# A change to a kernel

A Trainium2 kernel in raw Bass. Each change is traced through the code before it is run; then its result is given, and at the end why.

## The inputs

From the reference program:

~~~python
kernel_name = 'mk_dlrm_tower_d1_rec_r8_2fca9b'
~~~

The reference program's inputs, by name, type and shape:

~~~text
dense_ctx: float32 [512, 16]
ids: int32 [512, 32]
tbl_0: float32 [12500, 256]
tbl_1: float32 [1000, 256]
tbl_2: float32 [1000, 256]
tbl_3: float32 [1250, 256]
tbl_4: float32 [12500, 256]
tbl_5: float32 [12500, 256]
tbl_6: float32 [12500, 256]
tbl_7: float32 [1000, 256]
tbl_8: float32 [12500, 256]
tbl_9: float32 [1000, 256]
tbl_10: float32 [1250, 256]
tbl_11: float32 [1250, 256]
tbl_12: float32 [1000, 256]
tbl_13: float32 [1250, 256]
tbl_14: float32 [1000, 256]
tbl_15: float32 [1000, 256]
tbl_16: float32 [12500, 256]
tbl_17: float32 [1250, 256]
tbl_18: float32 [12500, 256]
tbl_19: float32 [1250, 256]
tbl_20: float32 [12500, 256]
tbl_21: float32 [1250, 256]
tbl_22: float32 [1250, 256]
tbl_23: float32 [1000, 256]
tbl_24: float32 [1000, 256]
tbl_25: float32 [1250, 256]
tbl_26: float32 [1250, 256]
tbl_27: float32 [1250, 256]
tbl_28: float32 [1250, 256]
tbl_29: float32 [1250, 256]
tbl_30: float32 [1000, 256]
tbl_31: float32 [1000, 256]
W_top1: float32 [512, 512]
b_top1: float32 [512]
W_top2: float32 [512, 256]
b_top2: float32 [256]
W_top3: float32 [256, 1]
~~~

## The kernel

This version passes the check below. Lines that stand in the diff are not repeated here, as marked.

~~~python
from contextlib import ExitStack
import concourse.bass as bass
from concourse import mybir
F32 = mybir.dt.float32
I32 = mybir.dt.int32
U8 = mybir.dt.uint8
ALU = mybir.AluOpType
ACT = mybir.ActivationFunctionType
P = 128
FIELDS = 32
QUADS = P // FIELDS
BATCH = 512
DIM = 256
CHUNKS = DIM // P
GROUPS = BATCH // QUADS
SLOTS = FIELDS // QUADS
H1 = 512
H2 = 256
N1 = H1 // P
# ... lines 20 to 61 stand in the diff
        def psum(name, shape):
            return ctx.enter_context(nc.psum_tensor(name, shape, F32))
        def sem(name):
            return ctx.enter_context(nc.semaphore(name))
        ids_sb = sb("ids_sb", [P, 2, FETCHES], I32)
        idx = sb("idx", [P, FETCHES], I32)
        ident = sb("ident", [P, P])
        rows = sb("rows", [P, RING, DIM])
# ... lines 70 to 83 stand in the diff
        vec_sb = sb("vec_sb", [P, N1 + 2 * N2])
        h1 = sb("h1", [P, N1, BLOCK])
        h2 = sb("h2", [P, N2, BLOCK])
        y_row = sb("y_row", [1, BATCH])
        single_u8 = single_rows[:].bitcast(U8)
        tables_u8 = tables.rearrange("r d -> (r d)").bitcast(U8)
# ... lines 90 to 107 stand in the diff
        vec_loaded = sem("vec_loaded")
        idx_ready = sem("idx_ready")
        row_summed = sem("row_summed")
        row_at_ready = sem("row_at_ready")
        ident_zeroed = sem("ident_zeroed")
        ident_ready = sem("ident_ready")
        numbered = sem("numbered")
# ... lines 115 to 127 stand in the diff
        z_dve = sem("z_dve")
        z_act = sem("z_act")
        h1_done = sem("h1_done")
        h1_act = sem("h1_act")
        h1_dve = sem("h1_dve")
        h2_done = sem("h2_done")
        h2_act = sem("h2_act")
        h2_dve = sem("h2_dve")
        y_done = sem("y_done")
# ... lines 137 to 159 stand in the diff
                skip_runtime_bounds_check_because="each DMA checks its own address against the table's end")
            for n, start in enumerate(starts):
# ... lines 162 to 172 stand in the diff
            sp.dma_start(ids_sb[:], ids).then_inc(ids_loaded, 16)
            sp.dma_start(single_sb[:], single_ids).then_inc(single_loaded, 16)
            sp.wait_ge(row_at_ready, 1)
            for lo in range(0, SP_ROWS, LOAD):
                for _ in fetch_rows(sp, mybir.EngineType.SP, lo, min(lo + LOAD, SP_ROWS)):
                    pass
            sp.wait_ge(y_copied, BLOCKS)
            sp.dma_start(y.rearrange("b o -> o b"), y_row[:]).then_inc(y_stored, 16)
            sp.wait_ge(y_stored, 16)
        @block.gpsimd
        def _(pool):
            nc.gpsimd.iota(hot_number_i[:], pattern=[[1, HOT_CHUNKS]], base=0,
                           channel_multiplier=HOT_CHUNKS).then_inc(numbered, 1)
            nc.gpsimd.memset(ident[:], 0.0).then_inc(ident_zeroed, 1)
            pool.wait_ge(ident_zeroed, 1)
            nc.gpsimd.affine_select(out=ident[:], in_=ident[:], compare_op=ALU.not_equal, fill=1.0,
                                    base=0, pattern=[[-1, P]], channel_multiplier=1).then_inc(ident_ready, 1)
            pool.wait_ge(idx_ready, 1)
            for n, fetch in enumerate(GATHERED):
                if n == RING:
                    pool.wait_ge(idx_ready, 2)
                if n >= RING:
                    pool.wait_ge(transposed, GATHERED[n - RING] + 1)
                pool.indirect_dma_start(rows[:, n % RING, :], None, tables,
                                        bass.IndirectOffsetOnAxis(idx[:, fetch:fetch + 1], 0)
# ... lines 198 to 282 stand in the diff
                pe.wait_ge(h2_dve, b + 1)
                for m in reversed(range(N2)):
                    if m == 0:
                        pe.wait_ge(h2_act, b + 1)
                    last = nc.tensor.matmul(y_ps, w3[:, m:m + 1], h2[:, m, :],
# ... lines 288 to 324 stand in the diff
            for lo, hi in ((0, RING + 1), (RING + 1, FETCHES)):
                nc.vector.tensor_tensor(idx[:, lo:hi], ids_sb[:, 0, lo:hi], ids_sb[:, 1, lo:hi],
                                        ALU.add).then_inc(idx_ready, 1)
            dve.wait_ge(single_loaded, 16)
            nc.vector.tensor_tensor(row_at[:], single_sb[:, 0, :], single_sb[:, 1, :],
                                    ALU.add).then_inc(row_summed, 1)
            dve.wait_ge(row_summed, 1)
# ... lines 332 to 357 stand in the diff
                                        ALU.add, ALU.max).then_inc(h1_dve, 1)
            def h2_relu(b):
                dve.wait_ge(h2_done, N2 * b + 2)
                nc.vector.tensor_scalar(h2[:, 1, :], h2_ps[1], b2[:, 1:2], 0.0,
                                        ALU.add, ALU.max).then_inc(h2_dve, 1)
# ... lines 363 to 388 stand in the diff
            h2_relu(b)
# ... lines 390 to 424 stand in the diff
                                          min(lo + LOAD, SP_ROWS + ACT_ROWS))
            rows_left = all_rows()
            def some_rows(pair):
                if pair in ACT_ROW_PAIRS:
                    if pair == ACT_ROW_PAIRS[0]:
# ... lines 430 to 490 stand in the diff
    import numpy as np
    import concourse.bacc as bacc
    from concourse.bass_utils import run_bass_kernel_spmd
# ... lines 494 to 518 stand in the diff
    }
    nc = bacc.Bacc("TRN2", target_bir_lowering=False, num_devices=1)
    args = [nc.dram_tensor(name, x.shape, mybir.dt.from_np(x.dtype), kind="ExternalInput").ap()
            for name, x in arrays.items()]
    y = nc.dram_tensor("y", (BATCH, 1), F32, kind="ExternalOutput").ap()
    tower_kernel(nc, *args, y)
    run = run_bass_kernel_spmd(nc, [arrays], core_ids=[0])
    return run.results[0]["y"]
~~~

## The check

Each version is built for the chip and then run in the instruction-level simulator with its race detector on. The run must end, and the outputs must be finite and agree with the reference within bounds. A version can fail by a data race, a semaphore race, a deadlock, NaN or inf, wrong values, a read of memory that it has not written, or a refusal by the build. The simulator fills memory that was never written with NaN and refuses most reads of bytes that still belong to an earlier tile.

## Change 1, to the kernel above

~~~diff
--- before.py
+++ after.py
@@ -20,42 +20,89 @@
 N2 = H2 // P
 DENSE = 16
 ROW_BYTES = DIM * 4
-LOOKED_UP = FIELDS - 1
-HOT_CHUNKS = 8
 BLOCK = 128
 BLOCKS = BATCH // BLOCK
 BLOCK_GROUPS = BLOCK // QUADS
-BLOCK_FETCHES = BLOCK_GROUPS - 1
-FETCHES = BLOCKS * BLOCK_FETCHES
-OWN = QUADS * LOOKED_UP
+HOT = 4
+COLD = FIELDS - HOT
+HOT_CHUNKS = 8
+HOT_BATCH = BATCH - BLOCK
+UNITS = HOT * (BLOCKS - 1)
+UNIT_STEPS = HOT_CHUNKS * CHUNKS
+MASKS = 3
+OWN = QUADS * COLD
+BLOCK_FETCHES = (BLOCK_GROUPS,) + (BLOCK_GROUPS - HOT,) * (BLOCKS - 1)
+FIRST_FETCH = tuple(sum(BLOCK_FETCHES[:b]) for b in range(BLOCKS))
+FETCHES = sum(BLOCK_FETCHES)
 PAIRS = FETCHES // 2
 RING = 24
-OCTET = 8
-SINGLE = (43, 84, 119)
-SP_ROWS = 352
+PARTS = ((0, 14), (14, 24), (24, 32))
+SINGLE = (43, 83, 109)
+SP_ROWS = 320
 ACT_ROWS = P * len(SINGLE) - SP_ROWS
-ACT_ROW_PAIRS = range(20, 36)
+ACT_ROW_PAIRS = range(10, 42)
 LOAD = 32
 GATHERED = tuple(n for n in range(FETCHES) if n not in SINGLE)
+IDLE_AT = {46: 8, 51: 8, 53: 8, 55: 8, 56: 8}
 IDLE_PASSES = 17
+def block_of(fetch):
+    return max(b for b in range(BLOCKS) if fetch >= FIRST_FETCH[b])
 def group_of(fetch):
-    return fetch + fetch // BLOCK_FETCHES
+    b = block_of(fetch)
+    return BLOCK_GROUPS * b + fetch - FIRST_FETCH[b]
 def groups_by(pair):
-    fetches = 2 * pair + 2
-    return fetches + fetches // BLOCK_FETCHES
+    fetch = 2 * pair + 2
+    return group_of(fetch) if fetch < FETCHES else GROUPS
+def last_pair(b):
+    return (FIRST_FETCH[b] + BLOCK_FETCHES[b]) // 2 - 1
 def dots_by_pair():
     at = {}
-    for octet in range(GROUPS // OCTET - 1):
-        first = next(pair for pair in range(PAIRS + 2) if groups_by(pair - 2) >= OCTET * (octet + 1))
-        for n, part in enumerate(((0, 3), (3, 6), (6, 8))):
-            at.setdefault(first + n, []).append((octet, part))
+    for b in range(BLOCKS):
+        for n, (_, end) in enumerate(PARTS):
+            if (b, n) >= (BLOCKS - 1, len(PARTS) - 2):
+                continue
+            first = next(pair for pair in range(PAIRS) if groups_by(pair) >= BLOCK_GROUPS * b + end) + 2
+            pieces = ((0, 4), (4, 8)) if n == len(PARTS) - 1 else ((0, 2), (2, 4), (4, 6), (6, 8))
+            for i, piece in enumerate(pieces):
+                at.setdefault(first + i, []).append((len(PARTS) * b + n, piece))
     return at
 DOTS_AT = dots_by_pair()
-BLOCK_READY = {b: 1 + max(pair for pair, work in DOTS_AT.items()
-                          for octet, _ in work if octet == (b + 1) * BLOCK_GROUPS // OCTET - 1)
-               for b in range(BLOCKS - 1)}
-def tower_kernel(nc, ids, single_ids, hot_ids, hot_table, tables, dense, w1, w2, vectors, y):
-    hot_rows = hot_table.shape[0] // HOT_CHUNKS
+BLOCK_READY = {b: last_pair(b) + 4 for b in range(BLOCKS - 1)}
+def mlp_stages():
+    at = {}
+    for b, ready in BLOCK_READY.items():
+        if b < BLOCKS - 2:
+            for n in range(2 * N1):
+                at.setdefault(ready + n, []).append(("h1", b, n // 2, n % 2, 2))
+            for m in range(N2):
+                at.setdefault(ready + 2 * N1 + 1 + m, []).append(("h2", b, m))
+            at.setdefault(ready + 2 * N1 + 4, []).append(("y", b))
+        else:
+            for m in range(N1):
+                at.setdefault(ready + m, []).append(("h1", b, m, 0, 1))
+            for m in range(N2):
+                at.setdefault(ready + N1 + 1, []).append(("h2", b, m))
+            at.setdefault(ready + N1 + 3, []).append(("y", b))
+    return at
+MLP_AT = mlp_stages()
+def lookups_by_pair():
+    at = {}
+    pair = 1
+    for unit in range(UNITS):
+        first = 0
+        for steps in (5, 5, 6) if unit < HOT else (4, 4, 4, 4):
+            at[pair] = (unit, first, first + steps)
+            first += steps
+            pair += 1
+    return at
+LOOKUP_AT = lookups_by_pair()
+UNIT_END = {unit: pair for pair, (unit, _, end) in LOOKUP_AT.items() if end == UNIT_STEPS}
+UNIT_START = {unit: pair for pair, (unit, first, _) in LOOKUP_AT.items() if first == 0}
+LOAD_AT = {1: ("table", 1, 0), 2: ("table", 1, 1), 4: ("table", 2, 0), 5: ("table", 2, 1), 6: ("ids", 1),
+           7: ("table", 3, 0), 8: ("table", 3, 1), 9: ("ids", 2),
+           **{10 + n: ("w1", n) for n in range(SLOTS)}, 18: ("w2",)}
+def tower_kernel(nc, ids, single_ids, hot_ids, hot_tables, tables, dense, w1, w2, vectors, y):
+    hot_rows = hot_tables.shape[1] // HOT_CHUNKS
     with ExitStack() as ctx:
         def sb(name, shape, dt=F32):
             return ctx.enter_context(nc.sbuf_tensor(name, shape, dt))
@@ -70,14 +117,14 @@
         single_sb = sb("single_sb", [1, 2, SP_ROWS + ACT_ROWS], I32)
         row_at = sb("row_at", [1, SP_ROWS + ACT_ROWS], I32)
         single_rows = sb("single_rows", [P, len(SINGLE), DIM])
-        hot_ids_sb = sb("hot_ids_sb", [P, BATCH], I32)
+        hot_ids_sb = sb("hot_ids_sb", [P, BLOCKS - 1, HOT, BLOCK], I32)
         hot_number_i = sb("hot_number_i", [P, HOT_CHUNKS], I32)
         hot_number = sb("hot_number", [P, HOT_CHUNKS])
-        hot_sb = sb("hot_sb", [P, HOT_CHUNKS, DIM])
-        mask = sb("mask", [P, HOT_CHUNKS, BATCH])
-        hot_xt = sb("hot_xt", [P, CHUNKS, BATCH])
-        xt = sb("xt", [P, 2, 2, CHUNKS, QUADS, FIELDS])
-        last_xt = sb("last_xt", [P, 2, CHUNKS, QUADS, FIELDS])
+        hot_sb = sb("hot_sb", [P, HOT, HOT_CHUNKS, DIM])
+        mask = sb("mask", [P, MASKS, HOT_CHUNKS, BLOCK])
+        hot_xt = sb("hot_xt", [P, CHUNKS, HOT_BATCH, HOT])
+        xt = sb("xt", [P, 2, CHUNKS, 2, QUADS, FIELDS])
+        last_xt = sb("last_xt", [P, BLOCKS - 1, CHUNKS, HOT, QUADS, FIELDS])
         z = sb("z", [P, SLOTS, BATCH])
         w1_sb = sb("w1_sb", [P, SLOTS, H1])
         w2_sb = sb("w2_sb", [P, N1, H2])
@@ -90,18 +137,18 @@
         b1 = vec_sb[:, 0:N1]
         b2 = vec_sb[:, N1:N1 + N2]
         w3 = vec_sb[:, N1 + N2:N1 + 2 * N2]
-        xt_ps = psum("xt_ps", [P, 2, 2, CHUNKS, P])
-        gram_ps = psum("gram_ps", [P, 2, OCTET, P])
+        xt_ps = psum("xt_ps", [P, 2, CHUNKS, 2, P])
+        gram_ps = psum("gram_ps", [P, 3, 16, FIELDS])
+        hot_ps = psum("hot_ps", [P, 4, BLOCK])
         act_ps = psum("act_ps", [P, 4, BLOCK])
         dve_ps = psum("dve_ps", [P, 4, BLOCK])
         h1_ps = [act_ps[:, 0, :], dve_ps[:, 0, :], act_ps[:, 1, :], dve_ps[:, 1, :]]
         h2_ps = [act_ps[:, 2, :], dve_ps[:, 2, :]]
         y_ps = dve_ps[0:1, 3, :]
-        hot_ps = [act_ps[:].rearrange("p a b -> p (a b)"), dve_ps[:].rearrange("p a b -> p (a b)")]
         ids_loaded = sem("ids_loaded")
         single_loaded = sem("single_loaded")
-        hot_ids_loaded = sem("hot_ids_loaded")
-        hot_loaded = [sem(f"hot_loaded_{n}") for n in range(2)]
+        hot_ids_loaded = [sem(f"hot_ids_loaded_{n}") for n in range(BLOCKS - 1)]
+        hot_loaded = [[sem(f"hot_loaded_{l}_{n}") for n in range(2)] for l in range(HOT)]
         dense_loaded = sem("dense_loaded")
         w1_loaded = sem("w1_loaded")
         w2_loaded = sem("w2_loaded")
@@ -115,13 +162,13 @@
         number_ready = sem("number_ready")
         mask_ready = sem("mask_ready")
         looked_up = sem("looked_up")
-        hot_dve = sem("hot_dve")
-        hot_act = sem("hot_act")
+        hot_copied = sem("hot_copied")
         rows_landed = [sem(f"rows_landed_{n}") for n in range(RING)]
         single_landed = [sem(f"single_landed_{n}") for n in range(len(SINGLE))]
         transposed = sem("transposed")
         xt_ready = sem("xt_ready")
-        xt_act = sem("xt_act")
+        xt_last_dve = sem("xt_last_dve")
+        xt_last_act = sem("xt_last_act")
         hot_placed = sem("hot_placed")
         hot_placed_last = sem("hot_placed_last")
         gram_done = sem("gram_done")
@@ -137,23 +184,38 @@
         y_copied = sem("y_copied")
         y_stored = sem("y_stored")
         z_by_quad = z[:].rearrange("p s (g q) -> p q g s", q=QUADS)
-        def copy_dots(copy, quads, first, count, part):
-            o, at = first // OCTET, first % OCTET
-            pieces = [(q, jq) for q in quads for jq in range(QUADS)][part[0]:part[1]]
-            for q, jq in pieces:
+        def first_group(part):
+            return BLOCK_GROUPS * (part // len(PARTS)) + PARTS[part % len(PARTS)][0]
+        def end_group(part):
+            return BLOCK_GROUPS * (part // len(PARTS)) + PARTS[part % len(PARTS)][1]
+        def copy_dots(copy, quads, part, piece):
+            first, end = first_group(part), end_group(part)
+            for q, jq in [(q, jq) for q in quads for jq in range(QUADS)][piece[0]:piece[1]]:
                 lo = 1 if jq == 0 else 0
-                j0 = SLOTS * jq
                 last = copy(
-                    z_by_quad[FIELDS * jq:FIELDS * (jq + 1), q, first:first + count, lo:SLOTS],
-                    gram_ps[FIELDS * q:FIELDS * (q + 1), o % 2, at:at + count, j0 + lo:j0 + SLOTS])
+                    z_by_quad[FIELDS * jq:FIELDS * (jq + 1), q, first:end, lo:SLOTS],
+                    gram_ps[FIELDS * q:FIELDS * (q + 1), part % 3, 0:end - first, SLOTS * jq + lo:SLOTS * (jq + 1)])
             return last
-        def copy_own(copy, bank, places):
-            return copy(
-                xt[:, bank, places].rearrange("p l k q f -> p (l k) q f")[:, :, :, 0:LOOKED_UP],
-                xt_ps[:, bank, places, :, 0:OWN].rearrange("p l k (q f) -> p (l k) q f", q=QUADS))
-        def copy_shared(copy, bank, place, fetch):
-            b, field = divmod(fetch, BLOCK_FETCHES)
-            return copy(last_xt[:, b % 2, :, :, field], xt_ps[:, bank, place, :, OWN:P])
+        def copy_own(copy, pair, places):
+            bank = pair % 2
+            if block_of(2 * pair) == 0:
+                return copy(xt[:, bank, :, places].rearrange("p k l q f -> p (k l q f)"),
+                            xt_ps[:, bank, :, places].rearrange("p k l r -> p (k l r)"))
+            return copy(xt[:, bank, :, places].rearrange("p k l q f -> p (k l) q f")[:, :, :, 0:COLD],
+                        xt_ps[:, bank, :, places, 0:OWN].rearrange("p k l (q f) -> p (k l) q f", q=QUADS))
+        def copy_shared(copy, fetch, ps, chunks, count):
+            b = block_of(fetch)
+            field = fetch - FIRST_FETCH[b]
+            to = last_xt[:, b - 1, chunks].rearrange("p k g q f -> p k (g q) f")
+            return copy(to[:, :, :, field:field + count].rearrange("p k s f -> p k f s"), ps)
+        def place_hot(copy, pair):
+            s = QUADS * group_of(2 * pair) - BLOCK
+            return copy(xt[:, pair % 2].rearrange("p k l q f -> p k (l q) f")[:, :, :, COLD:FIELDS],
+                        hot_xt[:, :, s:s + 2 * QUADS, :])
+        def place_hot_last(copy, b):
+            s = BLOCK * b - QUADS * HOT
+            return copy(last_xt[:, b - 1].rearrange("p k g q f -> p k (g q) f")[:, :, :, COLD:FIELDS],
+                        hot_xt[:, :, s:s + QUADS * HOT, :])
         def fetch_rows(engine, kind, lo, hi):
             _, starts = nc.values_load_multi_w_load_instructions(
                 row_at[:, lo:hi], engines=[kind], min_val=0, max_val=(tables.shape[0] - 1) * ROW_BYTES,
@@ -162,11 +224,6 @@
                 at, p = divmod(lo + n, P)
                 yield engine.dma_start(single_u8[p:p + 1, at, :], tables_u8[bass.ds(start, ROW_BYTES)]
                                        ).then_inc(single_landed[at], 16)
-        def block_at(pair, delay):
-            for b, ready in BLOCK_READY.items():
-                if ready + delay == pair:
-                    return b
-            return None
         block = ctx.enter_context(nc.Block())
         @block.sync
         def _(sp):
@@ -198,85 +255,99 @@
                                         ).then_inc(rows_landed[n % RING], 16)
         @block.tensor
         def _(pe):
-            def look_up():
-                for c in range(HOT_CHUNKS):
-                    if c % (HOT_CHUNKS // 2) == 0:
-                        pe.wait_ge(hot_loaded[c // (HOT_CHUNKS // 2)], 16)
-                    pe.wait_ge(mask_ready, c + 1)
-                    for k in range(CHUNKS):
-                        last = nc.tensor.matmul(hot_ps[k], hot_sb[0:hot_rows, c, P * k:P * (k + 1)],
-                                                mask[0:hot_rows, c, :],
-                                                start=(c == 0), stop=(c == HOT_CHUNKS - 1))
-                        if c == HOT_CHUNKS - 1:
-                            last.then_inc(looked_up, 1)
-            def transpose_fetch(fetch, bank, place):
+            def fetched(fetch):
                 if fetch in SINGLE:
                     n = SINGLE.index(fetch)
-                    x = single_rows[:, n, :]
                     pe.wait_ge(single_landed[n], 16 * P)
-                else:
-                    n = GATHERED.index(fetch)
-                    x = rows[:, n % RING, :]
-                    pe.wait_ge(rows_landed[n % RING], 16 * (n // RING + 1))
+                    return single_rows[:, n, :]
+                n = GATHERED.index(fetch)
+                pe.wait_ge(rows_landed[n % RING], 16 * (n // RING + 1))
+                return rows[:, n % RING, :]
+            def transpose_fetch(fetch):
+                x = fetched(fetch)
                 for k in range(CHUNKS):
-                    last = nc.tensor.transpose(xt_ps[:, bank, place, k, :], x[:, P * k:P * (k + 1)], ident[:])
+                    last = nc.tensor.transpose(xt_ps[:, fetch // 2 % 2, k, fetch % 2, :], x[:, P * k:P * (k + 1)],
+                                               ident[:])
                 last.then_inc(transposed, 1)
             def gram_group(g, group_xt):
-                octet = g // OCTET
-                if g % OCTET == 0 and octet >= 2:
-                    pe.wait_ge(z_dve, octet - 1)
-                    pe.wait_ge(z_act, octet - 1)
+                b, at = divmod(g, BLOCK_GROUPS)
+                n = max(n for n in range(len(PARTS)) if at >= PARTS[n][0])
+                part = len(PARTS) * b + n
+                if at == PARTS[n][0] and part >= 3:
+                    pe.wait_ge(z_dve, part - 2)
+                    pe.wait_ge(z_act, part - 2)
                 for k in range(CHUNKS):
                     for q in range(QUADS):
                         x = group_xt[:, k, q, :]
-                        last = nc.tensor.matmul(gram_ps[FIELDS * q:FIELDS * (q + 1), octet % 2, g % OCTET, 0:FIELDS], x, x,
-                                                start=(k == 0), stop=(k == CHUNKS - 1))
+                        last = nc.tensor.matmul(gram_ps[FIELDS * q:FIELDS * (q + 1), part % 3, at - PARTS[n][0], :],
+                                                x, x, start=(k == 0), stop=(k == CHUNKS - 1))
                 last.then_inc(gram_done, 1)
+            def gram_fetch(fetch):
+                gram_group(group_of(fetch), xt[:, fetch // 2 % 2, :, fetch % 2])
             def gram_last(b):
-                pe.wait_ge(hot_placed_last, b + 1)
-                gram_group(BLOCK_GROUPS * (b + 1) - 1, last_xt[:, b % 2])
-            def transpose_pair(pair):
-                for place in range(2):
-                    transpose_fetch(2 * pair + place, pair % 2, place)
+                pe.wait_ge(hot_placed_last, b)
+                for n in range(HOT):
+                    gram_group(BLOCK_GROUPS * (b + 1) - HOT + n, last_xt[:, b - 1, :, n])
+            def wait_placed(pair):
+                if block_of(2 * pair) > 0:
+                    pe.wait_ge(hot_placed, pair - last_pair(0))
             def gram_pair(pair):
                 pe.wait_ge(xt_ready, pair + 1)
-                pe.wait_ge(hot_placed, pair + 1)
+                wait_placed(pair)
                 for place in range(2):
-                    fetch = 2 * pair + place
-                    gram_group(group_of(fetch), xt[:, pair % 2, place])
-                    if (fetch + 1) % BLOCK_FETCHES == 0:
-                        gram_last(fetch // BLOCK_FETCHES)
-            def h1_part(b, m):
-                if m == 0 and b:
-                    pe.wait_ge(h2_act, b)
-                elif m == 1 and b:
-                    pe.wait_ge(y_copied, b)
-                elif m >= 2:
-                    pe.wait_ge(h1_dve if m % 2 else h1_act, 2 * b + 1)
-                for s in range(SLOTS):
+                    gram_fetch(2 * pair + place)
+                b = block_of(2 * pair)
+                if b and pair == last_pair(b):
+                    gram_last(b)
+            def look_up(unit, first, end):
+                l, b = unit % HOT, unit // HOT
+                for step in range(first, end):
+                    k, c = divmod(step, HOT_CHUNKS)
+                    if step == 0:
+                        pe.wait_ge(mask_ready, unit + 1)
+                        if unit:
+                            pe.wait_ge(hot_copied, unit)
+                    if b == 0 and k == 0 and c % (HOT_CHUNKS // 2) == 0:
+                        pe.wait_ge(hot_loaded[l][2 * c // HOT_CHUNKS], 16)
+                    last = nc.tensor.matmul(hot_ps[:, k, :], hot_sb[0:hot_rows, l, c, P * k:P * (k + 1)],
+                                            mask[0:hot_rows, unit % MASKS, c, :],
+                                            start=(c == 0), stop=(c == HOT_CHUNKS - 1))
+                if end == UNIT_STEPS:
+                    last.then_inc(looked_up, 1)
+            def idle(passes):
+                for _ in range(passes):
+                    nc.tensor.transpose(hot_ps[:, 0, :], ident[:], ident[:])
+            def h1_part(b, m, n, count):
+                if n == 0:
+                    if m == 0 and b:
+                        pe.wait_ge(h2_act, b)
+                    elif m == 1 and b:
+                        pe.wait_ge(y_copied, b)
+                    elif m >= 2:
+                        pe.wait_ge(h1_dve if m % 2 else h1_act, 2 * b + 1)
+                if n == 0 and m == 0:
+                    parts = len(PARTS) * (b + 1)
+                    pe.wait_ge(z_dve, parts)
+                    pe.wait_ge(z_act, parts)
+                    if b == 0:
+                        pe.wait_ge(dense_loaded, 16)
+                        pe.wait_ge(w1_loaded, 16 * SLOTS)
+                for s in range(SLOTS // count * n, SLOTS // count * (n + 1)):
                     last = nc.tensor.matmul(h1_ps[m], w1_sb[:, s, P * m:P * (m + 1)],
                                             z[:, s, BLOCK * b:BLOCK * (b + 1)],
                                             start=(s == 0), stop=(s == SLOTS - 1))
-                last.then_inc(h1_done, 1)
-            def h1_first(b):
-                octets = (b + 1) * BLOCK_GROUPS // OCTET
-                pe.wait_ge(z_dve, octets)
-                pe.wait_ge(z_act, octets)
-                if b == 0:
-                    pe.wait_ge(dense_loaded, 16)
-                    pe.wait_ge(w1_loaded, 16 * SLOTS)
-                h1_part(b, 0)
-            def h2_all(b):
+                if n == count - 1:
+                    last.then_inc(h1_done, 1)
+            def h2_part(b, m):
                 if b == 0:
                     pe.wait_ge(w2_loaded, 16)
                 pe.wait_ge(h1_act, 2 * b + 2)
-                for m in range(N2):
-                    for k in range(N1):
-                        if m == 0 and k == N1 - 1:
-                            pe.wait_ge(h1_dve, 2 * b + 2)
-                        last = nc.tensor.matmul(h2_ps[m], w2_sb[:, k, P * m:P * (m + 1)],
-                                                h1[:, k, :], start=(k == 0), stop=(k == N1 - 1))
-                    last.then_inc(h2_done, 1)
+                for k in range(N1):
+                    if m == 0 and k == N1 - 1:
+                        pe.wait_ge(h1_dve, 2 * b + 2)
+                    last = nc.tensor.matmul(h2_ps[m], w2_sb[:, k, P * m:P * (m + 1)],
+                                            h1[:, k, :], start=(k == 0), stop=(k == N1 - 1))
+                last.then_inc(h2_done, 1)
             def y_all(b):
                 if b == 0:
                     pe.wait_ge(vec_loaded, 16)
@@ -288,37 +359,52 @@
                                             start=(m == N2 - 1), stop=(m == 0))
                 last.then_inc(y_done, 1)
             def mlp_at(pair):
-                for stage, delay in ((h1_first, 0), (lambda b: h1_part(b, 1), 1), (lambda b: h1_part(b, 2), 2),
-                                     (lambda b: h1_part(b, 3), 3), (h2_all, 5), (y_all, 7)):
-                    b = block_at(pair, delay)
-                    if b is not None:
-                        stage(b)
-            look_up()
+                for kind, *what in MLP_AT.get(pair, ()):
+                    if kind == "h1":
+                        h1_part(*what)
+                    elif kind == "h2":
+                        h2_part(*what)
+                    else:
+                        y_all(*what)
             pe.wait_ge(ident_ready, 1)
-            transpose_pair(0)
+            for place in range(2):
+                transpose_fetch(place)
             for pair in range(1, PAIRS - 1):
-                transpose_pair(pair)
+                for place in range(2):
+                    transpose_fetch(2 * pair + place)
                 gram_pair(pair - 1)
+                if pair in LOOKUP_AT:
+                    look_up(*LOOKUP_AT[pair])
                 mlp_at(pair)
+                if pair in IDLE_AT:
+                    if pair == min(IDLE_AT):
+                        pe.wait_ge(hot_copied, UNITS)
+                    idle(IDLE_AT[pair])
             gram_pair(PAIRS - 2)
-            transpose_fetch(FETCHES - 2, 1, 0)
+            transpose_fetch(FETCHES - 2)
             pe.wait_ge(xt_ready, PAIRS)
-            pe.wait_ge(hot_placed, PAIRS)
-            gram_group(group_of(FETCHES - 2), xt[:, 1, 0])
-            transpose_fetch(FETCHES - 1, 0, 0)
-            pe.wait_ge(xt_act, 1)
-            pe.wait_ge(hot_placed, PAIRS + 1)
-            gram_group(group_of(FETCHES - 1), xt[:, 0, 0])
-            pe.wait_ge(xt_act, 2)
+            wait_placed(PAIRS - 1)
+            gram_fetch(FETCHES - 2)
+            x = fetched(FETCHES - 1)
+            for k in range(CHUNKS):
+                last = nc.tensor.transpose(xt_ps[:, k, 0, 0, :], x[:, P * k:P * (k + 1)], ident[:])
+            last.then_inc(transposed, 1)
+            pe.wait_ge(xt_last_dve, 1)
+            pe.wait_ge(xt_last_act, 1)
+            gram_fetch(FETCHES - 1)
             gram_last(BLOCKS - 1)
-            for _ in range(IDLE_PASSES):
-                nc.tensor.transpose(xt_ps[:, 1, 0, 0, :], ident[:], ident[:])
+            idle(IDLE_PASSES)
             b = BLOCKS - 1
-            h1_first(b)
-            for m in range(1, N1):
-                h1_part(b, m)
-            h2_all(b)
+            for m in range(N1):
+                h1_part(b, m, 0, 1)
+            for m in range(N2):
+                h2_part(b, m)
             y_all(b)
+        def last_own(copy, k):
+            return copy(xt[:, (PAIRS - 1) % 2, k, 1, :, 0:COLD],
+                        xt_ps[:, k, 0, 0, 0:OWN].rearrange("p (q f) -> p q f", q=QUADS))
+        def last_shared(copy, k):
+            return copy_shared(copy, FETCHES - 1, xt_ps[:, k, 0:1, 0:1, OWN:P], slice(k, k + 1), 1)
         @block.vector
         def _(dve):
             dve.wait_ge(ids_loaded, 16)
@@ -332,26 +418,30 @@
             nc.vector.tensor_scalar(row_at[:], row_at[:], ROW_BYTES, None, ALU.mult).then_inc(row_at_ready, 1)
             dve.wait_ge(numbered, 1)
             nc.vector.tensor_copy(hot_number[:], hot_number_i[:]).then_inc(number_ready, 1)
-            dve.wait_ge(number_ready, 1)
-            dve.wait_ge(hot_ids_loaded, 16)
-            for c in range(HOT_CHUNKS):
-                nc.vector.tensor_scalar(mask[0:hot_rows, c, :], hot_ids_sb[0:hot_rows, :],
-                                        hot_number[0:hot_rows, c:c + 1], None, ALU.is_equal).then_inc(mask_ready, 1)
-            dve.wait_ge(looked_up, CHUNKS)
-            nc.vector.tensor_copy(hot_xt[:, 1, :], hot_ps[1]).then_inc(hot_dve, 1)
+            def make_mask(unit):
+                l, b = unit % HOT, unit // HOT
+                if unit == 0:
+                    dve.wait_ge(number_ready, 1)
+                if l == 0:
+                    dve.wait_ge(hot_ids_loaded[b], 16)
+                if unit >= MASKS:
+                    dve.wait_ge(looked_up, unit - MASKS + 1)
+                for c in range(HOT_CHUNKS):
+                    last = nc.vector.tensor_scalar(mask[0:hot_rows, unit % MASKS, c, :],
+                                                   hot_ids_sb[0:hot_rows, b, l, :],
+                                                   hot_number[0:hot_rows, c:c + 1], None, ALU.is_equal)
+                last.then_inc(mask_ready, 1)
             def copy_pair(pair):
                 dve.wait_ge(transposed, 2 * pair + 2)
-                for place in range(2):
-                    copy_shared(nc.vector.tensor_copy, pair % 2, place, 2 * pair + place)
-                copy_own(nc.vector.tensor_copy, pair % 2, slice(0, 2)).then_inc(xt_ready, 1)
-            def dots(first, count, part):
-                dve.wait_ge(gram_done, first + count)
-                return copy_dots(nc.vector.tensor_copy, (0, 1), first, count, part)
-            def dots_at(pair):
-                for octet, part in DOTS_AT.get(pair, ()):
-                    last = dots(OCTET * octet, OCTET, part)
-                    if part[1] == 8:
-                        last.then_inc(z_dve, 1)
+                if block_of(2 * pair):
+                    copy_shared(nc.vector.tensor_copy, 2 * pair, xt_ps[:, pair % 2, :, :, OWN:P],
+                                slice(0, CHUNKS), 2)
+                copy_own(nc.vector.tensor_copy, pair, slice(0, 2)).then_inc(xt_ready, 1)
+            def dots(part, piece):
+                dve.wait_ge(gram_done, end_group(part))
+                last = copy_dots(nc.vector.tensor_copy, (0, 1), part, piece)
+                if piece[1] == 8:
+                    last.then_inc(z_dve, 1)
             def h1_relu(b, m):
                 dve.wait_ge(h1_done, N1 * b + m + 1)
                 nc.vector.tensor_scalar(h1[:, m, :], h1_ps[m], b1[:, m:m + 1], 0.0,
@@ -363,26 +453,38 @@
             def y_copy(b):
                 dve.wait_ge(y_done, b + 1)
                 nc.vector.tensor_copy(y_row[:, BLOCK * b:BLOCK * (b + 1)], y_ps).then_inc(y_copied, 1)
-            def mlp_at(pair):
-                for stage, delay in ((lambda b: h1_relu(b, 1), 2), (lambda b: h1_relu(b, 3), 4),
-                                     (h2_relu, 6), (y_copy, 8)):
-                    b = block_at(pair, delay)
-                    if b is not None:
-                        stage(b)
+            def mlp_behind(pair):
+                for kind, b, *what in MLP_AT.get(pair - 1, ()):
+                    if kind == "h1" and what[0] % 2 and what[1] == what[2] - 1:
+                        h1_relu(b, what[0])
+                    elif kind == "h2" and what[0] == 1:
+                        h2_relu(b)
+                    elif kind == "y":
+                        y_copy(b)
             for pair in range(PAIRS - 1):
                 copy_pair(pair)
                 if pair == 2:
                     dve.wait_ge(vec_loaded, 16)
-                dots_at(pair)
-                mlp_at(pair)
-            dots_at(PAIRS - 1)
-            dots_at(PAIRS)
-            octet = GROUPS - OCTET
+                if pair == 0:
+                    make_mask(0)
+                    make_mask(1)
+                for unit in range(2, UNITS):
+                    if pair == UNIT_START[unit] - 2:
+                        make_mask(unit)
+                for part, piece in DOTS_AT.get(pair, ()):
+                    dots(part, piece)
+                mlp_behind(pair)
+            part = len(PARTS) * BLOCKS - 1
+            dots(part - 1, (0, 4))
             dve.wait_ge(transposed, FETCHES - 1)
-            copy_shared(nc.vector.tensor_copy, 1, 0, FETCHES - 2)
-            copy_own(nc.vector.tensor_copy, 1, slice(0, 1)).then_inc(xt_ready, 1)
-            dots(octet, OCTET // 2, (0, 8))
-            dots(octet + OCTET // 2, OCTET // 2, (0, 8)).then_inc(z_dve, 1)
+            copy_shared(nc.vector.tensor_copy, FETCHES - 2, xt_ps[:, (PAIRS - 1) % 2, :, 0:1, OWN:P],
+                        slice(0, CHUNKS), 1)
+            copy_own(nc.vector.tensor_copy, PAIRS - 1, slice(0, 1)).then_inc(xt_ready, 1)
+            dots(part - 1, (4, 8))
+            dve.wait_ge(transposed, FETCHES)
+            last_own(nc.vector.tensor_copy, 0)
+            last_shared(nc.vector.tensor_copy, 0).then_inc(xt_last_dve, 1)
+            dots(part, (0, 8))
             b = BLOCKS - 1
             h1_relu(b, 1)
             h1_relu(b, 3)
@@ -390,35 +492,32 @@
             y_copy(b)
         @block.scalar
         def _(act):
-            act.dma_start(hot_ids_sb[0:hot_rows, :], hot_ids.to_broadcast([hot_rows, BATCH])
-                          ).then_inc(hot_ids_loaded, 16)
-            hot_by_row = hot_table.rearrange("(p c) d -> p c d", c=HOT_CHUNKS)
-            for n in range(2):
+            hot_by_row = hot_tables.rearrange("l (p c) d -> l p c d", c=HOT_CHUNKS)
+            def load_table(l, n):
                 half = slice(n * HOT_CHUNKS // 2, (n + 1) * HOT_CHUNKS // 2)
-                act.dma_start(hot_sb[0:hot_rows, half, :], hot_by_row[:, half, :]).then_inc(hot_loaded[n], 16)
+                act.dma_start(hot_sb[0:hot_rows, l, half, :], hot_by_row[l, :, half, :]).then_inc(hot_loaded[l][n], 16)
+            def load_ids(b):
+                act.dma_start(hot_ids_sb[0:hot_rows, b].rearrange("p l n -> p (l n)"),
+                              hot_ids[b:b + 1, :].to_broadcast([hot_rows, HOT * BLOCK])
+                              ).then_inc(hot_ids_loaded[b], 16)
+            act.wait_ge(ids_loaded, 16)
+            load_ids(0)
+            load_table(0, 0)
+            load_table(0, 1)
             act.dma_start(vec_sb[:], vectors).then_inc(vec_loaded, 16)
             act.dma_start(z[0:FIELDS, 0, :], dense).then_inc(dense_loaded, 16)
-            act.wait_ge(looked_up, 1)
-            nc.scalar.copy(hot_xt[:, 0, :], hot_ps[0]).then_inc(hot_act, 1)
-            def place_hot(pair):
-                if pair >= 2:
-                    act.wait_ge(gram_done, groups_by(pair - 2))
-                for place in range(2):
-                    s = QUADS * group_of(2 * pair + place)
-                    last = nc.scalar.copy(xt[:, pair % 2, place, :, :, LOOKED_UP], hot_xt[:, :, s:s + QUADS])
-                last.then_inc(hot_placed, 1)
-            def place_hot_last(b):
-                if b >= 2:
-                    act.wait_ge(gram_done, BLOCK_GROUPS * (b - 1))
-                s = QUADS * (BLOCK_GROUPS * (b + 1) - 1)
-                nc.scalar.copy(last_xt[:, b % 2, :, :, LOOKED_UP], hot_xt[:, :, s:s + QUADS]
-                               ).then_inc(hot_placed_last, 1)
-            def load_weights(pair):
-                if pair < SLOTS:
-                    act.wait_ge(transposed, 2 * pair + 2)
-                    act.dma_start(w1_sb[:, pair, :], w1[:, pair, :]).then_inc(w1_loaded, 16)
-                elif pair == SLOTS:
-                    act.dma_start(w2_sb[:], w2.rearrange("(k p) n -> p k n", p=P)).then_inc(w2_loaded, 16)
+            def load_at(pair):
+                if pair in LOAD_AT:
+                    kind, *what = LOAD_AT[pair]
+                    act.wait_ge(transposed, 2 * pair)
+                    if kind == "table":
+                        load_table(*what)
+                    elif kind == "ids":
+                        load_ids(*what)
+                    elif kind == "w1":
+                        act.dma_start(w1_sb[:, what[0], :], w1[:, what[0], :]).then_inc(w1_loaded, 16)
+                    else:
+                        act.dma_start(w2_sb[:], w2.rearrange("(k p) n -> p k n", p=P)).then_inc(w2_loaded, 16)
             def all_rows():
                 for lo in range(SP_ROWS, SP_ROWS + ACT_ROWS, LOAD):
                     yield from fetch_rows(act, mybir.EngineType.Activation, lo,
@@ -430,61 +529,65 @@
                         act.wait_ge(row_at_ready, 1)
                     for _ in range(ACT_ROWS // len(ACT_ROW_PAIRS)):
                         next(rows_left)
-            def dots(first, count, part):
-                act.wait_ge(gram_done, first + count)
-                return copy_dots(nc.scalar.copy, (2, 3), first, count, part)
-            def dots_at(pair):
-                for octet, part in DOTS_AT.get(pair, ()):
-                    last = dots(OCTET * octet, OCTET, part)
-                    if part[1] == 8:
-                        last.then_inc(z_act, 1)
+            def copy_looked_up(unit):
+                l, b = unit % HOT, unit // HOT
+                act.wait_ge(looked_up, unit + 1)
+                nc.scalar.copy(hot_xt[:, :, BLOCK * b:BLOCK * (b + 1), l], hot_ps[:, 0:CHUNKS, :]
+                               ).then_inc(hot_copied, 1)
+            def place(pair):
+                if block_of(2 * pair):
+                    act.wait_ge(hot_copied, HOT * block_of(2 * pair))
+                    act.wait_ge(gram_done, groups_by(pair - 2))
+                    place_hot(nc.scalar.copy, pair).then_inc(hot_placed, 1)
+                    b = block_of(2 * pair)
+                    if 2 * pair == FIRST_FETCH[b]:
+                        place_hot_last(nc.scalar.copy, b).then_inc(hot_placed_last, 1)
+            def dots(part, piece):
+                act.wait_ge(gram_done, end_group(part))
+                last = copy_dots(nc.scalar.copy, (2, 3), part, piece)
+                if piece[1] == 8:
+                    last.then_inc(z_act, 1)
             def h1_relu(b, m):
                 act.wait_ge(h1_done, N1 * b + m + 1)
                 nc.scalar.activation(h1[:, m, :], h1_ps[m], ACT.Relu, bias=b1[:, m:m + 1]).then_inc(h1_act, 1)
             def h2_relu(b):
                 act.wait_ge(h2_done, N2 * b + 1)
                 nc.scalar.activation(h2[:, 0, :], h2_ps[0], ACT.Relu, bias=b2[:, 0:1]).then_inc(h2_act, 1)
-            def mlp_at(pair):
-                for stage, delay in ((lambda b: h1_relu(b, 0), 1), (lambda b: h1_relu(b, 2), 3), (h2_relu, 6)):
-                    b = block_at(pair, delay)
-                    if b is not None:
-                        stage(b)
-            act.wait_ge(hot_act, 1)
-            act.wait_ge(hot_dve, 1)
-            place_hot(0)
-            place_hot_last(0)
+            def mlp_behind(pair):
+                for kind, b, *what in MLP_AT.get(pair - 1, ()):
+                    if kind == "h1" and what[0] % 2 == 0 and what[1] == what[2] - 1:
+                        h1_relu(b, what[0])
+                    elif kind == "h2" and what[0] == 0:
+                        h2_relu(b)
             for pair in range(PAIRS - 1):
-                if pair + 1 < PAIRS - 1:
-                    place_hot(pair + 1)
-                if 2 * pair % BLOCK_FETCHES in (6, 7) and pair > BLOCK_FETCHES // 2:
-                    place_hot_last(2 * pair // BLOCK_FETCHES)
-                load_weights(pair)
+                load_at(pair)
+                for unit in range(UNITS):
+                    if UNIT_END[unit] == pair - 1:
+                        copy_looked_up(unit)
+                place(pair + 1)
                 if pair == 2:
                     act.wait_ge(vec_loaded, 16)
-                dots_at(pair)
-                mlp_at(pair)
+                for part, piece in DOTS_AT.get(pair, ()):
+                    dots(part, piece)
+                mlp_behind(pair)
                 some_rows(pair)
-            for n, (bank, done) in enumerate(((1, PAIRS - 3), (0, PAIRS - 2))):
-                dots_at(PAIRS - 1 + n)
-                act.wait_ge(gram_done, groups_by(done))
-                s = QUADS * group_of(FETCHES - 2 + n)
-                nc.scalar.copy(xt[:, bank, 0, :, :, LOOKED_UP], hot_xt[:, :, s:s + QUADS]).then_inc(hot_placed, 1)
-            octet = GROUPS - OCTET
-            dots(octet, OCTET // 2, (0, 4))
+            part = len(PARTS) * BLOCKS - 1
+            dots(part - 1, (0, 8))
             act.wait_ge(transposed, FETCHES)
-            copy_own(nc.scalar.copy, 0, slice(0, 1)).then_inc(xt_act, 1)
-            copy_shared(nc.scalar.copy, 0, 0, FETCHES - 1).then_inc(xt_act, 1)
-            dots(octet, OCTET // 2, (4, 8))
-            dots(octet + OCTET // 2, OCTET // 2, (0, 8)).then_inc(z_act, 1)
+            last_own(nc.scalar.copy, 1)
+            last_shared(nc.scalar.copy, 1).then_inc(xt_last_act, 1)
+            dots(part, (0, 8))
             b = BLOCKS - 1
             h1_relu(b, 0)
             h1_relu(b, 2)
             h2_relu(b)
-def interaction_weights(w_top1):
+def interaction_weights(w_top1, order):
     import numpy as np
     out = np.zeros((QUADS, FIELDS, SLOTS, w_top1.shape[1]), w_top1.dtype)
+    number = np.zeros((FIELDS, FIELDS), np.int64)
     i, j = np.triu_indices(FIELDS, k=1)
-    out[j // SLOTS, i, j % SLOTS] = w_top1[:len(i)]
+    number[i, j] = number[j, i] = np.arange(len(i))
+    out[j // SLOTS, i, j % SLOTS] = w_top1[number[order[i], order[j]]]
     out[0, :DENSE, 0] = w_top1[len(i):]
     return out.reshape(P, SLOTS, -1)
 def kernel(**inputs):
@@ -494,25 +597,30 @@
     a = {name: np.asarray(x) for name, x in inputs.items()}
     tables = [a[f"tbl_{f}"] for f in range(FIELDS)]
     starts = np.cumsum([0] + [len(t) for t in tables[:-1]]).astype(np.int32)
+    by_size = sorted(range(FIELDS), key=lambda f: len(tables[f]))
+    order = np.array(sorted(by_size[HOT:]) + by_size[:HOT])
     sample = np.zeros((P, FETCHES), np.int64)
     field = np.zeros((P, FETCHES), np.int64)
     for fetch in range(FETCHES):
-        b, shared_field = divmod(fetch, BLOCK_FETCHES)
-        sample[:OWN, fetch] = QUADS * group_of(fetch) + np.arange(OWN) // LOOKED_UP
-        field[:OWN, fetch] = np.arange(OWN) % LOOKED_UP
-        sample[OWN:, fetch] = BLOCK * (b + 1) - QUADS + np.arange(QUADS)
-        field[OWN:, fetch] = shared_field
+        b = block_of(fetch)
+        width = COLD if b else FIELDS
+        own = QUADS * width
+        sample[:own, fetch] = QUADS * group_of(fetch) + np.arange(own) // width
+        field[:own, fetch] = order[np.arange(own) % width]
+        sample[own:, fetch] = BLOCK * (b + 1) - (P - own) + np.arange(P - own)
+        field[own:, fetch] = order[fetch - FIRST_FETCH[b]] if b else 0
     ids = np.stack([a["ids"][sample, field], starts[field]], axis=1)
     dense = np.zeros((FIELDS, BATCH), a["dense_ctx"].dtype)
     dense[:DENSE] = a["dense_ctx"].T
     arrays = {
         "ids": np.ascontiguousarray(ids),
         "single_ids": np.ascontiguousarray(ids[:, :, list(SINGLE)].transpose(1, 2, 0).reshape(1, 2, -1)),
-        "hot_ids": np.ascontiguousarray(a["ids"][:, LOOKED_UP]).reshape(1, BATCH),
-        "hot_table": np.ascontiguousarray(tables[LOOKED_UP]),
+        "hot_ids": np.ascontiguousarray(
+            a["ids"][BLOCK:, order[COLD:]].reshape(BLOCKS - 1, BLOCK, HOT).transpose(0, 2, 1).reshape(BLOCKS - 1, -1)),
+        "hot_tables": np.stack([tables[f] for f in order[COLD:]]),
         "tables": np.concatenate(tables, axis=0),
         "dense": dense,
-        "w1": interaction_weights(a["W_top1"]),
+        "w1": interaction_weights(a["W_top1"], order),
         "w2": np.ascontiguousarray(a["W_top2"]),
         "vectors": np.ascontiguousarray(np.concatenate(
             [a[n].reshape(-1, P) for n in ("b_top1", "b_top2", "W_top3")], axis=0).T),
~~~

### Trace

1. Hunks in order.
- Constants: `HOT = 4`, `COLD = 28`, `BLOCK_FETCHES`, `FIRST_FETCH`, `PARTS`, and the tables `DOTS_AT`, `MLP_AT`, `LOOKUP_AT`, `UNIT_END`, `LOAD_AT`.
- SBUF tensors: `hot_ids_sb`, `hot_sb`, `mask`, `hot_xt`, `xt`, `last_xt` reshaped.
- PSUM: `xt_ps`, `gram_ps` reshaped, `hot_ps` given its own tensor.
- Semaphores: `hot_copied`, `xt_last_dve`, `xt_last_act` added; `hot_dve`, `hot_act`, `xt_act` removed; `hot_ids_loaded` becomes a list and `hot_loaded` a list of lists.
- Copy helpers: `copy_dots`, `copy_own`, `copy_shared`, `place_hot`, `place_hot_last`; `block_at` removed.
- TensorE: lookups spread over pairs, MLP cut into stages, idle transposes.
- VectorE: `make_mask`, dots by part, new tail.
- ScalarE: loads by pair, `copy_looked_up`, `place`, new tail.
- Host: `order`, stacked hot tables, reordered weights.

2. Numbers. `BLOCK_FETCHES` = (32, 28, 28, 28), `FIRST_FETCH` = (0, 32, 60, 88), `FETCHES` = 116, `PAIRS` = 58, `UNITS` = 12, `UNIT_STEPS` = 16. Blocks begin at pairs 0, 16, 30 and 44; `last_pair` gives 15, 29, 43, 57.

3. PSUM space. `xt_ps` has 2*2*2*128 fp32 per partition = 4096 B, two banks. `gram_ps` has 3*16*32*4 = 6144 B, three banks, each part in its own. `hot_ps`, `act_ps` and `dve_ps` take 2048 B each. The total is eight banks, exactly the size of PSUM.

4. Does one accumulation group clear another's bits? In `gram_group` the q groups of a bank interleave over k, but each writes its own 32 partitions; the Trainium skill's PSUM page has `first_mm` clear one bank on the quadrants written. In `look_up`, k = 0 runs c = 0..7 before k = 1 starts, so the finished k = 0 sum loses only its bits, not its data. The split `h1_part` of m = 0 spans pairs 19 and 20, and between the halves only `xt_ps`, `gram_ps` and `hot_ps` are written. These close.

5. The `xt` and `xt_ps` rings. `gram_pair(pair - 1)` does `pe.wait_ge(xt_ready, pair + 1)` on its own argument, so the transposes of pair p, issued after `gram_pair(p - 2)`, follow the copy out of the same bank. DVE's `copy_pair(p)` waits `transposed >= 2p + 2`, and those transposes stand behind `gram_pair(p - 2)` on TensorE, whose matmuls complete in program order per the Trainium skill's TensorE page. ScalarE's `place(pair)` waits `gram_done >= groups_by(pair - 2)`; for pair 16 that is 30 groups, all that pair 14 and its predecessors contain. This closes.

6. Shapes. `place_hot` writes [P, 2, 8, 4] from `hot_xt[:, :, s:s + 8, :]`, the same shape. `copy_shared` for a pair writes k, f, s = 2, 2, 16 from `xt_ps[..., 112:128]`, 2, 2, 16. `copy_looked_up` writes [P, 2, 128] from `hot_ps[:, 0:2, :]`. ScalarE and VectorE may read PSUM and write SBUF. All agree.

7. Lookup schedule by hand. `lookups_by_pair` starts at pair 1. Units 0..3 take three pairs each with 5 + 5 + 6 = 16 steps: 1-3, 4-6, 7-9, 10-12. Units 4..11 take four pairs each: unit 4 is 13-16, unit 5 is 17-20, unit 6 is 21-24, unit 7 is 25-28, unit 8 is 29-32, unit 9 is 33-36, unit 10 is 37-40, unit 11 is 41-44. So `UNIT_END` is 12 for unit 3, 28 for unit 7, 40 for unit 10 and 44 for unit 11.

8. Masks. From unit 3 on, `make_mask(unit)` runs on DVE at `UNIT_START[unit] - 2` and waits `looked_up >= unit - 2`. Unit 3 at DVE pair 8 needs one lookup, which ends at pair 3; unit 11 at pair 39 needs `looked_up >= 9`, unit 8, ended at pair 32. Its slot 11 % 3 = 2 is then free. This closes.

9. Are the looked-up values copied before they are placed? On ScalarE, iteration `pair` runs `copy_looked_up(unit)` where `UNIT_END[unit] == pair - 1`, then `place(pair + 1)`, which contains `act.wait_ge(hot_copied, HOT * block_of(2 * pair))` on its own argument.
- Block 1: `place(16)` runs in iteration 15 and needs 4. Unit 3 is copied in iteration 13. Satisfied.
- Block 2: `place(30)` runs in iteration 29 and needs 8. Unit 7 ends at 28, so its copy runs in iteration 29 too, ahead of the place. Satisfied with no slack.
- Block 3: `place(44)` runs in iteration 43. `block_of(88)` = 3, so it needs 12.

10. Following block 3. By iteration 43 the copies issued are those with `UNIT_END` at most 42: units 0..10, the last in iteration 41. `hot_copied` is 11. Unit 11 has `UNIT_END` 44, so its copy is issued in iteration 45. The only increment of `hot_copied` is `then_inc(hot_copied, 1)` in `copy_looked_up`, on ScalarE itself. ScalarE therefore stops at `hot_copied >= 12` and the twelfth increment stands two iterations later in the same instruction stream.

11. Could another engine free it? Only ScalarE increments `hot_copied`. TensorE can continue somewhat: unit 11's start waits `hot_copied >= 11`, which holds, and its matmuls may even advance. That changes `looked_up`, not `hot_copied`. TensorE then meets `wait_placed(44)` in `gram_pair(44)`, which needs `hot_placed >= 44 - 15 = 29`; only 28 placements (pairs 16..43) have been made. It may stop earlier on another semaphore, but it cannot pass this one. DVE and SP then starve on `transposed` and `y_copied`. The arithmetic agrees with the design: a hot block has 14 pairs, while four units at four pairs take 16, so the lookups lose two pairs per block; the slack covers block 2 but not block 3.

12. Earlier faults before that point? The MLP stages for block 0 start at pair 19 after `z_dve >= 3`; parts 0..2 have their last pieces at pairs 11, 16 and 18. In `act_ps`, m = 2 waits `h1_act >= 2b + 1` before writing the bank that ScalarE read. In `dve_ps`, m = 3 waits `h1_dve`, and the next block's m = 1 waits `y_copied`. `hot_ps` is rewritten only after `hot_copied >= unit`. No race appears before pair 43.

13. Remaining places. `single_rows` for fetch 83 needs SP's rows only, and fetch 109 needs ScalarE's 64 rows, issued two per pair over pairs 10..41. `IDLE_AT` at pair 46 waits `hot_copied >= 12`, which is likewise never met. The host `order` matches `interaction_weights(a["W_top1"], order)`.

14. Weighing. Spaces, shapes, bank sharing and ring reuse close. The wait in `place(44)` for a copy that the same engine issues two iterations later holds on every schedule, because it depends on ScalarE's program order alone. The forecast is a deadlock, with ScalarE at `hot_copied >= 12` and TensorE behind it for want of a placement.

Verdict before the run: it deadlocks (chance of passing: 3 in 100).

### Result

The version deadlocked.

~~~text
DeadlockException: Deadlock detected!
simulate(): machine quiescent with 17 timeline(s) still parked — deadlock:
  core 0 I-1026: parked on SemWait { wait: SyncWait { sync_type: semaphore, id: 170, ant_name: Some("y_copied"), wait_mode: sem_ge_imm, wait_value: Some(4), wait_reg: None }, receive_overhead_ns: 0 }
  core 0 I-2930: parked on SemWait { wait: SyncWait { sync_type: semaphore, id: 158, ant_name: Some("hot_placed"), wait_mode: sem_ge_imm, wait_value: Some(29), wait_reg: None }, receive_overhead_ns: 12 }
  core 0 I-3812: parked on SemWait { wait: SyncWait { sync_type: semaphore, id: 154, ant_name: Some("transposed"), wait_mode: sem_ge_imm, wait_value: Some(94), wait_reg: None }, receive_overhead_ns: 7 }
[cut]
~~~

## Trying a fix

Steps 7, 9 and 10 found it: `hot_placed` 29 is `wait_placed(44)` starved by `place(44)`, and `transposed` 94 is `copy_pair(46)` behind it. The message is cut before ScalarE's own wait. Unit 11 must end by pair 42; shortening units 4 to 7 supplies that at the schedule's source.

~~~diff
--- before.py
+++ after.py
@@ -91,5 +91,5 @@
     for unit in range(UNITS):
         first = 0
-        for steps in (5, 5, 6) if unit < HOT else (4, 4, 4, 4):
+        for steps in (5, 5, 6) if unit < 2 * HOT else (4, 4, 4, 4):
             at[pair] = (unit, first, first + steps)
             first += steps
~~~

Units 4 to 7 now occupy pairs 13 to 24 and units 8 to 11 pairs 25 to 40. Their copies precede `place(30)` and `place(44)`, and the idle wait for 12 copies at pair 46 is also met. Mask starts and copies follow the same table, and every unit still has 16 steps. Mask slots and `hot_ps` keep their waits. The remaining risk is a fault in the last block that the deadlock hid; its counts appear to close. Chance of passing: 92 in 100.

The patched version passed the check.

The pass confirms that the lookups now finish early enough for `place(44)` and that no second fault lay behind it in the simulator; no chip ran it. The patch cures the fault and adds no wait. It gives up the thinner spreading of units 4 to 7, and pairs 41 to 44 carry no lookup. Giving three pairs to each of units 8 to 11 instead would, by the table, also end unit 11 at pair 40.

## Why change 1 failed

The rule comes from the code: a wait cannot be met by a later increment of its own in-order engine. Before the change, TensorE ran the whole `look_up()` ahead of its first transpose, and ScalarE waited for `hot_act` and `hot_dve` before `place_hot(0)`, so no schedule table stood between copy and placement. A chip would hang too (not run): the Trainium skill's page on hangs lists unsatisfiable semaphore waits as a cause.

The trace in hindsight. Steps 7, 9 and 10 decided it, and step 11 named the wait at which TensorE parked. The zero slack that step 9 found for block 2 is gone in the patched version: unit 7 ends at pair 24 and is copied in iteration 25, ahead of `place(30)` in iteration 29. Unit 11 is copied in iteration 41, so the `IDLE_AT` wait of step 13 is met as well. The mask waits of step 8 still close: the mask of unit 11 is made at pair 35, and unit 8 ended at pair 28. No deciding step rested on left-out lines.

To carry over. When work is spread over loop trips by a table, compute for each block the trip of its last producer and the trip of the first wait that counts it, through the last block; if one engine issues both, the producer must come first in its order.
